# A change to a kernel

A Trainium2 kernel in Tile for eight cores. Each change is traced through the code before it is run; then its result is given, and at the end why.

## The inputs

From the reference program:

~~~python
kernel_name = 'mk_flamingo_gated_d1_seqx_r4_180e52'
~~~

The reference program's inputs, by name, type and shape, before any split over the cores:

~~~text
x: bfloat16 [8, 512, 256]
ctx_768: bfloat16 [8, 512, 192]
g_xattn: bfloat16 [1]
g_ffn: bfloat16 [1]
L0_xattn_Wq: bfloat16 [256, 256]
L0_xattn_Wk: bfloat16 [256, 192]
L0_xattn_Wv: bfloat16 [256, 192]
L0_xattn_Wo: bfloat16 [256, 256]
L0_xattn_bo: bfloat16 [256]
L0_ffn_router_ln_scale: bfloat16 [256]
L0_ffn_router_ln_bias: bfloat16 [256]
L0_ffn_router_w: bfloat16 [8, 256]
L0_ffn_router_b: bfloat16 [8]
L0_ffn_expert_ln_scale: bfloat16 [8, 256]
L0_ffn_expert_ln_bias: bfloat16 [8, 256]
L0_ffn_w1: bfloat16 [8, 1024, 256]
L0_ffn_b1: bfloat16 [8, 1024]
L0_ffn_w2: bfloat16 [8, 256, 1024]
L0_ffn_b2: bfloat16 [8, 256]
~~~

## The kernel

This version passes the check below.

~~~python
import contextlib
import concourse.bass as bass
import concourse.tile as tile
from concourse import mybir
from concourse.libnrt import PhysicalAddress, logical_to_physical_core_id
from concourse.replica_groups import get_dma_mask_from_physical
ACT = mybir.ActivationFunctionType
ALU = mybir.AluOpType
AX = mybir.AxisListType
BF = mybir.dt.bfloat16
F16 = mybir.dt.float16
F32 = mybir.dt.float32
I32 = mybir.dt.int32
U32 = mybir.dt.uint32
ENG = mybir.EngineType
PSUM = bass.MemoryType.PSUM
GROUPS = [list(range(8))]
S8 = ("core_a", "core_b", "hbm")
def input_shard_spec():
    return {
        "x": (S8, None, None),
        "ctx_768": (S8, None, None),
        "L0_ffn_expert_ln_scale": (S8, None),
        "L0_ffn_expert_ln_bias": (S8, None),
        "L0_ffn_w1": (S8, None, None),
        "L0_ffn_b1": (S8, None),
        "L0_ffn_w2": (S8, None, None),
        "L0_ffn_b2": (S8, None),
    }
def kernel(tc, ins, outs):
    nc = tc.nc
    out = outs[0][:]
    ins = {k: a[:] for k, a in ins.items()}
    v, g, s, pe, sp = nc.vector, nc.gpsimd, nc.scalar, nc.tensor, nc.sync
    with (
        tc.tile_pool(name="const", bufs=1) as cp,
        tc.tile_pool(name="work", bufs=1) as wp,
        tc.tile_pool(name="wt", bufs=1) as wtp,
    ):
        x_sb = cp.tile([128, 4, 256], BF, name="x_sb")
        ctx_sb = cp.tile([128, 4, 192], BF, name="ctx_sb")
        wq_sb = cp.tile([128, 2, 256], BF, name="wq_sb")
        wk_sb = cp.tile([128, 2, 192], BF, name="wk_sb")
        wv_sb = cp.tile([128, 2, 192], BF, name="wv_sb")
        wo_sb = cp.tile([128, 2, 256], BF, name="wo_sb")
        w1_sb = cp.tile([128, 8, 256], BF, name="w1_sb")
        w2_sb = cp.tile([128, 2, 1024], BF, name="w2_sb")
        ident = cp.tile([128, 128], BF, name="ident")
        nident = cp.tile([128, 128], BF, name="nident")
        tri = cp.tile([128, 128], BF, name="tri")
        ones = cp.tile([128, 128], BF, name="ones")
        zz = cp.tile([128, 512], BF, name="zz")
        mhalf = cp.tile([128, 4], F32, name="mhalf")
        vec = cp.tile([14, 128], BF, name="vec")
        vecr = cp.tile([6, 128], BF, name="vecr")
        g2 = cp.tile([128, 2], BF, name="g2")
        bo_sb = cp.tile([1, 256], BF, name="bo_sb")
        rw_sb = cp.tile([8, 256], BF, name="rw_sb")
        rb_bc = cp.tile([128, 8], BF, name="rb_bc")
        iota = cp.tile([128, 1025], F16, name="iota")
        iota32 = cp.tile([128, 1025], I32, name="iota32")
        ap = tc.alloc_tile_pool(name="attn", bufs=1)
        vaug = ap.tile([128, 4, 4, 65], BF, name="vaug")
        kT = [ap.tile([128, 512], BF, name=f"kT{p}") for p in range(2)]
        qT = [ap.tile([128, 512], BF, name=f"qT{h}") for h in range(4)]
        mine1 = wtp.tile([128, 2062], BF, name="mine1")
        mine2 = wtp.tile([128, 2048], BF, name="mine2")
        wall1 = wtp.tile([128, 8, 2062], BF, name="wall1")
        wall2 = wtp.tile([128, 8, 2048], BF, name="wall2")
        yes = [wp.tile([128, 2, 512], BF, name=f"ye{j}") for j in range(2)]
        rec = [nc.dram_tensor(f"slot_records{j}", [1024, 2], F32)[:] for j in range(8)]
        manual = contextlib.ExitStack()
        manual.enter_context(tc.manual_schedule(engines={ENG.PE, ENG.Activation, ENG.DVE, ENG.Pool, ENG.SP}))
        sp.dma_start(x_sb[:], ins["x"][0].rearrange("(p i) d -> p i d", i=4))
        s.dma_start(ctx_sb[:], ins["ctx_768"][0].rearrange("(p i) d -> p i d", i=4))
        sp.dma_start(wk_sb[:], ins["L0_xattn_Wk"].rearrange("(e p) d -> p e d", p=128))
        s.dma_start(wq_sb[:], ins["L0_xattn_Wq"].rearrange("(e p) d -> p e d", p=128))
        sp.dma_start(w1_sb[:], ins["L0_ffn_w1"][0].rearrange("(t p) d -> p t d", p=128))
        s.dma_start(wv_sb[:], ins["L0_xattn_Wv"].rearrange("(e p) d -> p e d", p=128))
        sp.dma_start(w2_sb[:], ins["L0_ffn_w2"][0].rearrange("(t p) h -> p t h", p=128))
        sp.dma_start(g2[:, 0:1], ins["g_xattn"].unsqueeze(0).to_broadcast([128, 1]))
        sp.dma_start(g2[:, 1:2], ins["g_ffn"].unsqueeze(0).to_broadcast([128, 1]))
        sp.dma_start(bo_sb[:], ins["L0_xattn_bo"].unsqueeze(0))
        sp.dma_start(wo_sb[:], ins["L0_xattn_Wo"].rearrange("(e p) d -> p e d", p=128))
        sp.dma_start(rw_sb[:], ins["L0_ffn_router_w"])
        sp.dma_start(rb_bc[:], ins["L0_ffn_router_b"].unsqueeze(0).to_broadcast([128, 8]))
        v.memset(zz[:], 0.0)
        for t in rec:
            sp.dma_start(t.rearrange("(q s) w -> q (s w)", q=16), zz[0:16, 0:256].bitcast(F32))
        v.memset(ident[:], 0.0)
        g.affine_select(out=ident[:], in_=ident[:], compare_op=ALU.not_equal, fill=1.0, base=0, pattern=[[-1, 128]], channel_multiplier=1)
        for off, n, src in (
            (0, 8, ins["L0_ffn_b1"][0]),
            (8, 2, ins["L0_ffn_expert_ln_scale"][0]),
            (10, 2, ins["L0_ffn_expert_ln_bias"][0]),
            (12, 2, ins["L0_ffn_b2"][0]),
        ):
            g.dma_start(vec[off : off + n, :], src.rearrange("(r c) -> r c", c=128))
        v.memset(mhalf[:], -0.5)
        for h in range(4):
            o = 64 - h % 2 * 64
            v.memset(qT[h][o : o + 64, :], 0.0)
        class Norm:
            def __init__(self, src, eps, one_plus, name):
                self.src, self.eps, self.op = src, eps, one_plus
                self.st = wp.tile([128, 4, 6], F32, name=name + "_st")
                self.mv = wp.tile([128, 4, 2], F32, name=name + "_mv")
                self.ve = wp.tile([128, 4], F32, name=name + "_ve")
                self.rs = wp.tile([128, 4], F32, name=name + "_rs")
                self.mr = wp.tile([128, 4], F32, name=name + "_mr")
            def stats(self, j):
                p = slice(2 * j, 2 * j + 2)
                for i in (2 * j, 2 * j + 1):
                    v.bn_stats(out=self.st[:, i, :], in_=self.src(i))
                for i in (2 * j, 2 * j + 1):
                    v.bn_aggr(out=self.mv[:, i, :], in_=self.st[:, i, :])
                v.tensor_scalar(out=self.ve[:, p], in0=self.mv[:, p, 1], scalar1=self.op, scalar2=self.eps, op0=ALU.mult, op1=ALU.add)
                g.tensor_tensor(out=self.rs[:, p], in0=self.ve[:, p], in1=mhalf[:, p], op=ALU.pow)
        with (
            tc.tile_pool(name="ps_x1", bufs=2, space=PSUM) as ps_x1,
            tc.tile_pool(name="ps_b", bufs=3, space=PSUM) as ps_b,
            tc.tile_pool(name="ps_c", bufs=3, space=PSUM) as ps_c,
        ):
            def B():
                return ps_b.tile([128, 512], F32, name="pb")
            def C():
                return ps_c.tile([128, 512], F32, name="pc")
            def as_bf(t):
                return t[:].bitcast(BF)
            def transpose_pair(src, dst, j, alloc=C):
                t = as_bf(alloc())
                for k in range(2):
                    for i in range(2):
                        pe.transpose(t[:, k * 256 + i * 128 : k * 256 + (i + 1) * 128], src[:, 2 * j + i, k * 128 : (k + 1) * 128], ident[:])
                v.tensor_copy(dst[:, :, j * 256 : (j + 1) * 256], t[:, 0:512].rearrange("p (k t) -> p k t", k=2))
            def sq_weight(src, name, copy, alloc=C):
                w = ap.tile([128, 2, 256], BF, name=name)
                t = as_bf(alloc())
                for k in range(2):
                    for e in range(2):
                        pe.transpose(t[:, (k * 2 + e) * 128 : (k * 2 + e + 1) * 128], src[:, e, k * 128 : (k + 1) * 128], ident[:])
                copy(w[:].rearrange("p k e -> p (k e)"), t[:, 0:512])
                return w
            def kv_weight(src, name, copy):
                w = ap.tile([96, 2, 256], BF, name=name)
                t = as_bf(C())
                for k in range(2):
                    for e in range(2):
                        pe.transpose(t[0:96, (k * 2 + e) * 128 : (k * 2 + e + 1) * 128], src[:, e, k * 96 : (k + 1) * 96], ident[:])
                copy(w[:].rearrange("p k e -> p (k e)"), t[0:96, 0:512])
                return w
            def warm(n, t):
                for _ in range(n):
                    pe.matmul(t[:], lhsT=zz[:, 0:128], rhs=zz[:], start=True, stop=True)
            def own_w1(k, copy):
                t = as_bf(C())
                for h in range(8):
                    pe.transpose(t[:, h * 128 : (h + 1) * 128], w1_sb[:, h, k * 128 : (k + 1) * 128], ident[:])
                copy(mine1[:, k * 1024 : (k + 1) * 1024], t)
            def pair_mm(p, wT, xT, alloc):
                m = alloc()
                for k in range(2):
                    pe.matmul(m[:], lhsT=wT[:, k, p * 128 : (p + 1) * 128], rhs=xT[:, k, :], start=k == 0, stop=k == 1)
                return m
            def head_copy(copy, dst, m, h):
                o = h % 2 * 64
                copy(dst[h][o : o + 64, :], m[o : o + 64, :])
            early = B()
            warm(4, early)
            x1 = wp.tile([128, 4, 256], F32, name="x1")
            xp1 = [ps_x1.tile([128, 512], F32, name="px") for _ in range(2)]
            for j in range(2):
                pe.matmul(xp1[j][:], lhsT=ident[:], rhs=x_sb[:, 2 * j : 2 * j + 2, :], start=True, stop=True)
            xn = ap.tile([128, 4, 256], BF, name="xn")
            n1 = Norm(lambda i: x_sb[:, i, :], 1e-5, 1.0, "ln1")
            n1.stats(0)
            n1.stats(1)
            for off, src in ((0, ins["L0_ffn_router_ln_scale"]), (2, ins["L0_ffn_router_ln_bias"]), (4, ins["L0_xattn_bo"])):
                g.dma_start(vecr[off : off + 2, :], src.rearrange("(r c) -> r c", c=128))
            cT = ap.tile([96, 2, 512], BF, name="cT")
            t = as_bf(C())
            for k in range(2):
                for i in range(4):
                    pe.transpose(t[0:96, k * 512 + i * 128 : k * 512 + (i + 1) * 128], ctx_sb[:, i, k * 96 : (k + 1) * 96], ident[:])
            for k in range(2):
                s.copy(cT[:, k, :], t[0:96, k * 512 : (k + 1) * 512])
            wkT = kv_weight(wk_sb, "wkT", s.copy)
            wqT = sq_weight(wq_sb, "wqT", s.copy, B)
            for i in range(4):
                v.tensor_scalar(out=xn[:, i, :], in0=x_sb[:, i, :], scalar1=n1.mv[:, i, 0:1], scalar2=n1.rs[:, i : i + 1], op0=ALU.subtract, op1=ALU.mult)
            xT = ap.tile([128, 2, 512], BF, name="xT")
            transpose_pair(xn, xT, 0)
            transpose_pair(xn, xT, 1)
            tokid = cp.tile([128, 4], I32, name="tokid")
            bot = ap.tile([128, 256], BF, name="bot")
            coll = contextlib.ExitStack()
            cc = coll.enter_context(tc.collective(replica_groups=GROUPS, shared_outs=[wall1[:], wall2[:]], sems=2))
            tg = cp.tile([128, 2], F32, name="tg")
            on = ap.tile([128, 4, 4, 64], BF, name="on")
            onv = on[:].rearrange("p i h d -> p i (h d)")
            oT = ap.tile([128, 2, 512], BF, name="oT")
            pT = [ap.tile([128, 4, 512], BF, name=f"pT{h}") for h in range(4)]
            rs = wp.tile([128, 4, 4], F32, name="rs")
            def probs(h, kt):
                sc = B()
                pe.matmul(sc[:], lhsT=kT[h // 2][:, kt * 128 : (kt + 1) * 128], rhs=qT[h][:], start=True, stop=True)
                s.activation(pT[h][:, kt, :], sc[:], ACT.Exp, scale=0.125)
            def probs_half(h, kt, j):
                sc = B()
                for u in range(2):
                    pe.matmul(sc[:, u * 256 : (u + 1) * 256], lhsT=kT[h // 2][:, (kt + u) * 128 : (kt + u + 1) * 128], rhs=qT[h][:, j * 256 : (j + 1) * 256], start=True, stop=True)
                s.activation(pT[h][:, kt : kt + 2, j * 256 : (j + 1) * 256], sc[:].rearrange("p (u t) -> p u t", u=2), ACT.Exp, scale=0.125)
            os = {}
            def values(h, lo=0, hi=4, alloc=C):
                o = os[h, lo] = alloc()
                for i in range(lo, hi):
                    for kt in range(4):
                        pe.matmul(o[:, i * 65 : (i + 1) * 65], lhsT=pT[h][:, kt, i * 128 : (i + 1) * 128], rhs=vaug[:, kt, h, :], start=kt == 0, stop=kt == 3)
            def normalise(h, lo=0, hi=4):
                n = hi - lo
                ov = os[h, lo][:, lo * 65 : hi * 65].rearrange("p (i d) -> p i d", i=n)
                v.reciprocal(rs[:, h, lo:hi], ov[:, :, 64])
                v.scalar_tensor_tensor(out=on[:, lo:hi, h, :], in0=ov[:, :, 0:64], scalar=tg[:, 0:1], in1=rs[:, h, lo:hi].unsqueeze(2).to_broadcast([128, n, 64]), op0=ALU.mult, op1=ALU.mult)
            def heads_to_rows(k, lo=0, hi=4):
                t = as_bf(C())
                for i in range(lo, hi):
                    pe.transpose(t[:, i * 128 : (i + 1) * 128], onv[:, i, k * 128 : (k + 1) * 128], ident[:])
                v.tensor_copy(oT[:, k, lo * 128 : hi * 128], t[:, lo * 128 : hi * 128])
            def own_w2(hh, copy):
                t = as_bf(C())
                for h in range(4):
                    for k in range(2):
                        pe.transpose(t[:, (h * 2 + k) * 128 : (h * 2 + k + 1) * 128], w2_sb[:, k, (hh * 4 + h) * 128 : (hh * 4 + h + 1) * 128], ident[:])
                copy(mine2[:, hh * 1024 : (hh + 1) * 1024], t)
            def project_v(i):
                m = C()
                for j in range(2):
                    for k in range(2):
                        pe.matmul(m[:, j * 256 : (j + 1) * 256], lhsT=cT[:, k, (i + j) * 128 : (i + j + 1) * 128], rhs=wvT[:, k, :], start=k == 0, stop=k == 1)
                v.tensor_copy(vaug[:, i : i + 2, :, 0:64], m[:].rearrange("p (j h d) -> p j h d", j=2, h=4))
            def x1_of(i):
                return xp1[i // 2][:, (i % 2) * 256 : (i % 2 + 1) * 256]
            def project_bias():
                for j in range(2):
                    pe.matmul(xp1[j][:], lhsT=ones[:], rhs=bot[:].unsqueeze(1).to_broadcast([128, 2, 256]), start=False, stop=True, skip_group_check=True)
            def project_o(k, j):
                for i in (2 * j, 2 * j + 1):
                    pe.matmul(x1_of(i), lhsT=oT[:, k, i * 128 : (i + 1) * 128], rhs=woT[:, k, :], start=False, stop=True, skip_group_check=True)
            def router_bias():
                for k in range(2):
                    pe.matmul(lps[0][:, 0:32].rearrange("p (i e) -> p i e", i=4), lhsT=bob[:, k : k + 1].to_broadcast([128, 128]), rhs=rwc[:, k : k + 1, :].to_broadcast([128, 4, 8]), start=k == 0, stop=True, skip_group_check=True)
            def router_o(k, j):
                for i in (2 * j, 2 * j + 1):
                    pe.matmul(lps[0][:, i * 8 : (i + 1) * 8], lhsT=oT[:, k, i * 128 : (i + 1) * 128], rhs=wor[:, k, :], start=False, stop=True, skip_group_check=True)
            mk = [pair_mm(0, wkT, cT, B)]
            s.copy(kT[0][:], mk[0][:])
            mq = [pair_mm(0, wqT, xT, B)]
            head_copy(s.copy, qT, mq[0], 0)
            own_w1(0, v.tensor_copy)
            head_copy(v.tensor_copy, qT, mq[0], 1)
            probs(0, 0)
            own_w1(1, v.tensor_copy)
            t = as_bf(C())
            pe.transpose(t[:, 0:14], vec[:], ident[0:14, 0:14])
            v.tensor_copy(mine1[:, 2048:2062], t[:, 0:14])
            i1 = cc.remote_dma_broadcast_einops(wall1[:], mine1[:], remote_sem=cc.sems[0], repeat="R p f -> S p R f")
            g.memset(vaug[:, :, :, 64], 1.0)
            probs(0, 1)
            mk.append(pair_mm(1, wkT, cT, C))
            v.tensor_copy(kT[1][:], mk[1][:])
            probs(0, 2)
            mq.append(pair_mm(1, wqT, xT, C))
            head_copy(v.tensor_copy, qT, mq[1], 2)
            probs(0, 3)
            own_w2(0, v.tensor_copy)
            s.activation(tg[:], g2[:], ACT.Tanh)
            probs(1, 0)
            wvT = kv_weight(wv_sb, "wvT", v.tensor_copy)
            head_copy(s.copy, qT, mq[1], 3)
            probs(1, 1)
            own_w2(1, s.copy)
            i2 = cc.remote_dma_broadcast_einops(wall2[:], mine2[:], remote_sem=cc.sems[1], repeat="R p f -> S p R f")
            v.memset(ones[:], 1.0)
            v.memset(tri[:], 0.0)
            g.affine_select(out=tri[:], in_=tri[:], compare_op=ALU.is_ge, fill=1.0, base=0, pattern=[[-1, 128]], channel_multiplier=1)
            probs(1, 2)
            project_v(0)
            probs(1, 3)
            project_v(2)
            rps = as_bf(C())
            for k in range(2):
                pe.transpose(rps[:, k * 8 : (k + 1) * 8], rw_sb[:, k * 128 : (k + 1) * 128], ident[0:8, 0:8])
            pe.transpose(rps[:, 16:22], vecr[:], ident[0:6, 0:6])
            rv = cp.tile([128, 22], F32, name="rv")
            rwm = cp.tile([128, 2, 8], F32, name="rwm")
            rvb = cp.tile([128, 22], BF, name="rvb")
            rwb = cp.tile([128, 2, 8], BF, name="rwb")
            bob = cp.tile([128, 2], BF, name="bob")
            std1 = wp.tile([128, 4], F32, name="std1")
            v.tensor_copy(rv[:], rps[:, 0:22])
            for k in range(2):
                g.tensor_scalar(out=rwm[:, k, :], in0=rv[:, k * 8 : (k + 1) * 8], scalar1=rv[:, 16 + k : 17 + k], scalar2=None, op0=ALU.mult)
            g.tensor_copy(rwb[:], rwm[:])
            g.tensor_copy(rvb[:], rv[:])
            g.tensor_scalar(out=bob[:], in0=rv[:, 20:22], scalar1=tg[:, 0:1], scalar2=None, op0=ALU.mult)
            g.tensor_tensor(out=std1[:], in0=n1.ve[:], in1=n1.rs[:], op=ALU.mult)
            g.memset(bot[:], 0.0)
            g.tensor_scalar(out=bot[0:1, :], in0=bo_sb[:], scalar1=tg[0:1, 0:1], scalar2=None, op0=ALU.mult)
            g.iota(iota32[:], pattern=[[1, 1025]], base=0, channel_multiplier=0)
            g.tensor_copy(iota[:], iota32[:])
            g.iota(tokid[:], pattern=[[128, 4]], base=0, channel_multiplier=1)
            for a in yes:
                g.memset(a[:], 0.0)
            probs(2, 0)
            probs(2, 1)
            values(0)
            normalise(0)
            woT = sq_weight(wo_sb, "woT", v.tensor_copy)
            probs(2, 2)
            values(1)
            normalise(1)
            probs(2, 3)
            rwc = cp.tile([128, 2, 8], BF, name="rwc")
            wor = cp.tile([128, 2, 8], BF, name="wor")
            rb = cp.tile([128, 8], F32, name="rb")
            lgx = wp.tile([128, 4, 8], F32, name="lgx")
            rmp = C()
            for k in range(2):
                pe.matmul(rmp[:, 0:8], lhsT=ones[:], rhs=rwb[:, k, :], start=k == 0, stop=k == 1)
            for k in range(2):
                pe.matmul(rmp[:, 8:16], lhsT=rvb[:, 18 + k : 19 + k].to_broadcast([128, 128]), rhs=rvb[:, k * 8 : (k + 1) * 8], start=k == 0, stop=k == 1)
            v.scalar_tensor_tensor(out=rwc[:], in0=rmp[:, 0:8].unsqueeze(1).to_broadcast([128, 2, 8]), scalar=-1.0 / 256, in1=rwm[:], op0=ALU.mult, op1=ALU.add)
            v.tensor_tensor(out=rb[:], in0=rmp[:, 8:16], in1=rb_bc[:], op=ALU.add)
            probs_half(3, 0, 0)
            heads_to_rows(0)
            probs_half(3, 2, 0)
            wop = C()
            for k in range(2):
                for c in range(2):
                    pe.matmul(wop[:, k * 8 : (k + 1) * 8], lhsT=wo_sb[:, c, k * 128 : (k + 1) * 128], rhs=rwc[:, c, :], start=c == 0, stop=c == 1)
            for i in range(4):
                for k in range(2):
                    pe.matmul(wop[:, 16 + i * 8 : 24 + i * 8], lhsT=xT[:, k, i * 128 : (i + 1) * 128], rhs=rwc[:, k, :], start=k == 0, stop=k == 1)
            v.tensor_copy(wor[:].rearrange("p k e -> p (k e)"), wop[:, 0:16])
            v.tensor_tensor(out=lgx[:], in0=wop[:, 16:48].rearrange("p (i e) -> p i e", i=4), in1=std1[:].unsqueeze(2).to_broadcast([128, 4, 8]), op=ALU.mult)
            probs_half(3, 0, 1)
            values(2)
            normalise(2)
            probs_half(3, 2, 1)
            wtmp = wp.tile([128, 1], F32, name="wtmp")
            s.activation(wtmp[:], pT[3][:, 3, 511:512], ACT.Gelu)
            lps = [B()]
            values(3, 0, 2, B)
            normalise(3, 0, 2)
            project_bias()
            values(3, 2, 4, B)
            normalise(3, 2, 4)
            for j in range(2):
                project_o(0, j)
            heads_to_rows(1, 0, 2)
            heads_to_rows(1, 2, 4)
            router_bias()
            for j in range(2):
                router_o(0, j)
            for j in range(2):
                project_o(1, j)
            for j in range(2):
                router_o(1, j)
            idle = B()
            warm(6, idle)
            z = wp.tile([128, 4, 256], BF, name="z")
            n2 = Norm(x1_of, 1e-5 * 1e-6, 1.0 + 1e-6, "ln2")
            raw = wp.tile([128, 4, 8], F32, name="raw")
            lg = wp.tile([128, 4, 8], F32, name="lg")
            m8 = wp.tile([128, 4, 8], F32, name="m8")
            ix = wp.tile([128, 4, 8], U32, name="ix")
            ixf = wp.tile([128, 4, 2], F32, name="ixf")
            eq = wp.tile([128, 2, 4, 8], BF, name="eq")
            mask = wp.tile([128, 4, 8], BF, name="mask")
            dl = wp.tile([128, 4], F32, name="dl")
            th = wp.tile([128, 4], F32, name="th")
            ci = wp.tile([1, 16], I32, name="ci")
            good = wp.tile([1, 1], I32, name="good")
            cnt = wp.tile([128, 8], F32, name="cnt")
            base = wp.tile([128, 9], F32, name="base")
            q1 = wp.tile([128, 4, 8], F32, name="q1")
            pos = wp.tile([128, 4, 8], F32, name="pos")
            ok = wp.tile([128, 16], F32, name="ok")
            okb = wp.tile([128, 16], BF, name="okb")
            okm = wp.tile([128, 1], BF, name="okm")
            def apply(j):
                p = slice(2 * j, 2 * j + 2)
                v.scalar_tensor_tensor(out=n2.mr[:, p], in0=n2.mv[:, p, 0], scalar=-1.0, in1=n2.rs[:, p], op0=ALU.mult, op1=ALU.mult)
                for i in (2 * j, 2 * j + 1):
                    s.activation(z[:, i, :], x1_of(i), ACT.Identity, scale=n2.rs[:, i : i + 1], bias=n2.mr[:, i : i + 1])
            def logits(j):
                p = slice(2 * j, 2 * j + 2)
                v.tensor_tensor(out=raw[:, p, :], in0=lps[0][:, j * 16 : j * 16 + 16].rearrange("p (i e) -> p i e", i=2), in1=lgx[:, p, :], op=ALU.add)
            def top2(j):
                p, tiles = slice(2 * j, 2 * j + 2), (2 * j, 2 * j + 1)
                for i in tiles:
                    v.scalar_tensor_tensor(out=lg[:, i, :], in0=raw[:, i, :], scalar=n2.rs[:, i : i + 1], in1=rb[:], op0=ALU.mult, op1=ALU.add)
                for i in tiles:
                    v.max(m8[:, i, :], lg[:, i, :])
                for i in tiles:
                    v.max_index(ix[:, i, :], m8[:, i, :], lg[:, i, :])
                v.tensor_copy(ixf[:, p, :], ix[:, p, 0:2])
                for r in range(2):
                    v.tensor_tensor(out=eq[:, r, p], in0=iota[:, 0:8].unsqueeze(1).to_broadcast([128, 2, 8]), in1=ixf[:, p, r : r + 1].to_broadcast([128, 2, 8]), op=ALU.is_equal)
                v.tensor_tensor(out=mask[:, p, :], in0=eq[:, 0, p], in1=eq[:, 1, p], op=ALU.add)
            def keep_x1():
                for j in range(2):
                    s.copy(x1[:, 2 * j : 2 * j + 2, :].rearrange("p i d -> p (i d)"), xp1[j][:])
            def counts():
                cps = C()
                pps = C()
                for i in range(4):
                    pe.matmul(cps[:, 0:8], lhsT=ones[:], rhs=mask[:, i, :], start=i == 0, stop=i == 3)
                pe.matmul(pps[:, 0:32], lhsT=tri[:], rhs=mask[:].rearrange("p i e -> p (i e)"), start=True, stop=True)
                for i in range(3):
                    n = 3 - i
                    pe.matmul(pps[:, (i + 1) * 8 : 32].rearrange("p (i e) -> p i e", e=8), lhsT=ones[:], rhs=mask[:, i : i + 1, :].to_broadcast([128, n, 8]), start=False, stop=True, skip_group_check=True)
                v.tensor_scalar(out=ci[:, 0:8], in0=cps[0:1, 0:8], scalar1=1.0, scalar2=None, op0=ALU.max)
                v.scalar_tensor_tensor(out=q1[:], in0=pps[:, 0:32].rearrange("p (i e) -> p i e", e=8), scalar=1.0, in1=mask[:], op0=ALU.add, op1=ALU.mult)
                v.tensor_copy(cnt[:], cps[:, 0:8])
                v.memset(base[:, 0:1], 0.0)
                v.tensor_tensor_scan(out=base[:, 1:9], data0=ones[:, 0:8], data1=cnt[:], initial=0.0, op0=ALU.mult, op1=ALU.add)
                v.tensor_copy(ci[:, 8:16], base[0:1, 0:8])
                v.tensor_copy(pos[:].rearrange("p i e -> p (i e)"), pps[:, 0:32])
                v.tensor_tensor(out=dl[:], in0=m8[:, :, 1], in1=m8[:, :, 0], op=ALU.subtract)
                s.activation(th[:], dl[:], ACT.Tanh, scale=0.5)
            rsv = rs[:].rearrange("p h i -> p (h i)")
            g.tensor_scalar(out=ok[:], in0=rsv, scalar1=2.0**-60, scalar2=None, op0=ALU.is_ge)
            g.tensor_scalar(out=okb[:], in0=rsv, scalar1=2.0**60, scalar2=None, op0=ALU.is_le)
            g.tensor_tensor(out=okb[:], in0=ok[:], in1=okb[:], op=ALU.mult)
            n2.stats(0)
            n2.stats(1)
            v.tensor_reduce(out=okm[:], in_=okb[:], axis=AX.X, op=ALU.min)
            okp = C()
            pe.matmul(okp[:, 0:1], lhsT=ones[:], rhs=okm[:], start=True, stop=True)
            warm(3, idle)
            logits(0)
            logits(1)
            v.tensor_scalar(out=good[:], in0=okp[0:1, 0:1], scalar1=1.0, scalar2=None, op0=ALU.max)
            apply(0)
            top2(0)
            apply(1)
            top2(1)
            keep_x1()
            flag = nc.values_load(good[0:1, 0:1], engines=[ENG.PE, ENG.Activation, ENG.DVE, ENG.Pool], min_val=1, max_val=128,
                                  skip_runtime_bounds_check_because="a count of 128 partitions, at least 1")
            with tc.If(flag < 128):
                negmax = wp.tile([128, 512], BF, name="negmax")
                mx = wp.tile([128, 4], BF, name="mx")
                v.memset(negmax[:], 0.0)
                v.memset(nident[:], 0.0)
                g.affine_select(out=nident[:], in_=nident[:], compare_op=ALU.not_equal, fill=-1.0, base=0, pattern=[[-1, 128]], channel_multiplier=1)
                for h in range(4):
                    for i in range(4):
                        m = B()
                        pe.matmul(m[:], lhsT=qT[h][:, i * 128 : (i + 1) * 128], rhs=kT[h // 2][:], start=True, stop=True)
                        v.tensor_reduce(out=mx[:, i : i + 1], in_=m[:], axis=AX.X, op=ALU.max)
                    nm = C()
                    for i in range(4):
                        pe.matmul(nm[:, i * 128 : (i + 1) * 128], lhsT=mx[:, i : i + 1].to_broadcast([128, 128]), rhs=nident[:], start=True, stop=True)
                    s.copy(negmax[0:1, :], nm[0:1, :])
                    for kt in range(4):
                        m = B()
                        pe.matmul(m[:], lhsT=kT[h // 2][:, kt * 128 : (kt + 1) * 128], rhs=qT[h][:], start=True, stop=False)
                        pe.matmul(m[:], lhsT=ones[:], rhs=negmax[:], start=False, stop=True)
                        s.activation(pT[h][:, kt, :], m[:], ACT.Exp, scale=0.125)
                    values(h)
                    normalise(h)
                xp1[:] = [ps_x1.tile([128, 512], F32, name="px") for _ in range(2)]
                lps[0] = B()
                for j in range(2):
                    pe.matmul(xp1[j][:], lhsT=ident[:], rhs=x_sb[:, 2 * j : 2 * j + 2, :], start=True, stop=True)
                project_bias()
                router_bias()
                for k in range(2):
                    heads_to_rows(k)
                    for j in range(2):
                        project_o(k, j)
                        router_o(k, j)
                for j in range(2):
                    n2.stats(j)
                    logits(j)
                    apply(j)
                    top2(j)
                keep_x1()
                s.activation(wtmp[:], pT[3][:, 3, 511:512], ACT.Gelu)
            counts()
            warm(3, C())
            cc.wait_inc(cc.sems[0], i1, acquire=[wall1[:]])
            cc.wait_inc(cc.sems[1], i2, acquire=[wall2[:]])
            coll.close()
        ap.release()
        nv = {}
        def load_counts(a, b):
            _, vals = nc.values_load_multi_w_load_instructions(
                ci[0:1, a:b], engines=[ENG.PE, ENG.Activation, ENG.DVE], min_val=1, max_val=512,
                skip_runtime_bounds_check_because="a count of 512 tokens, at least 1")
            for e, val in zip(range(a, b), vals):
                for q in (v, pe, s):
                    q.move_shape([q.shape_register(e)], [[(1, val)]])
        pgT = wp.tile([128, 8, 512], BF, name="pgT")
        yT = wp.tile([128, 2, 1536], BF, name="yT")
        y = wp.tile([128, 8, 256], BF, name="y")
        every = [wp.tile([128, 8, 256], BF, name=f"every{i}") for i in range(4)]
        wv32 = wp.tile([128, 8, 14], F32, name="wv32")
        slot = wp.tile([128, 2, 4], F32, name="slot")
        with (
            tc.tile_pool(name="hid", bufs=2, reuse_waits="tile") as hp,
            tc.tile_pool(name="sel", bufs=3, reuse_waits="tile") as selp,
            tc.tile_pool(name="ps_x", bufs=2, space=PSUM, reuse_waits="tile") as ps_x,
            tc.tile_pool(name="ps_h", bufs=3, space=PSUM, reuse_waits="tile") as ps_h,
            tc.tile_pool(name="ps_y", bufs=2, space=PSUM, reuse_waits="tile") as ps_y,
            tc.tile_pool(name="ps_g", bufs=1, space=PSUM, reuse_waits="tile") as ps_g,
        ):
            P, xg, hid, xp, yp = {}, {}, {}, {}, {}
            def dyn(q, ap_, e):
                return ap_.shape_from_register(q.shape_register(e))
            def select(e):
                P[e] = selp.tile([128, 4, 512], BF, name="P")
                for i in range(4):
                    v.tensor_scalar(out=dyn(v, P[e][:, i, :], e), in0=dyn(v, iota[:, 1:513], e), scalar1=q1[:, i, e : e + 1], scalar2=None, op0=ALU.is_equal)
            def dispatch(e, k, i):
                if i == 0:
                    xp[e, k] = ps_x.tile([128, 512], F32, name="xp")
                pe.matmul(dyn(pe, xp[e, k][:], e), lhsT=z[:, i, k * 128 : (k + 1) * 128], rhs=dyn(pe, P[e][:, i, :], e), start=i == 0, stop=i == 3)
            def gathered(e, k):
                if k == 0:
                    xg[e] = selp.tile([128, 2, 512], BF, name="xg")
                v.tensor_scalar(out=dyn(v, xg[e][:, k, :], e), in0=dyn(v, xp[e, k][:], e), scalar1=wv32[:, e, 8 + k : 9 + k], scalar2=wv32[:, e, 10 + k : 11 + k], op0=ALU.mult, op1=ALU.add)
            def first(e, h):
                if h == 0:
                    hid[e] = hp.tile([128, 8, 512], BF, name="hT")
                m = ps_h.tile([128, 512], F32, name="hp")
                for k in range(2):
                    pe.matmul(dyn(pe, m[:], e), lhsT=wall1[:, e, k * 1024 + h * 128 : k * 1024 + (h + 1) * 128], rhs=dyn(pe, xg[e][:, k, :], e), start=k == 0, stop=k == 1)
                s.activation(dyn(s, hid[e][:, h, :], e), dyn(s, m[:], e), ACT.Gelu, bias=wv32[:, e, h : h + 1])
            def second(e, k, h):
                if h == 0:
                    yp[e, k] = ps_y.tile([128, 512], F32, name="yp")
                pe.matmul(dyn(pe, yp[e, k][:], e), lhsT=wall2[:, e, h * 256 + k * 128 : h * 256 + (k + 1) * 128], rhs=dyn(pe, hid[e][:, h, :], e), start=h == 0, stop=h == 7)
            def biased(e, k):
                v.tensor_scalar(out=dyn(v, yes[e % 2][:, k, :], e), in0=dyn(v, yp[e, k][:], e), scalar1=wv32[:, e, 12 + k : 13 + k], scalar2=None, op0=ALU.add)
            def pack(e, k):
                v.tensor_copy(yT[:, k, bass.ds(bv[e], 512)], yes[e % 2][:, k, :])
            pay = wp.tile([128, 2, 4, 2], F32, name="pay")
            slotu = wp.tile([128, 2, 4], U32, name="slotu")
            sg = wp.tile([128, 8, 2], F32, name="sg")
            sg8 = wp.tile([128, 8, 8, 2], F32, name="sg8")
            def record_slots():
                pb = wp.tile([128, 4, 8], F32, name="pb")
                t8 = wp.tile([128, 2, 4, 8], F32, name="t8")
                v.tensor_tensor(out=pb[:], in0=pos[:], in1=base[:, 0:8].unsqueeze(1).to_broadcast([128, 4, 8]), op=ALU.add)
                v.tensor_tensor(out=t8[:], in0=pb[:].unsqueeze(1).to_broadcast([128, 2, 4, 8]), in1=eq[:], op=ALU.mult)
                v.tensor_reduce(out=slot[:], in_=t8[:], axis=AX.X, op=ALU.add)
                v.tensor_copy(slotu[:], slot[:])
                for r in range(2):
                    g.tensor_copy(pay[:, r, :, 0], tokid[:])
                    v.tensor_scalar(out=pay[:, r, :, 1], in0=th[:], scalar1=0.5 if r else -0.5, scalar2=0.5, op0=ALU.mult, op1=ALU.add)
                for r in range(2):
                    for i in range(4):
                        g.indirect_dma_start(rec[r * 4 + i], bass.IndirectOffsetOnAxis(ap=slotu[:, r, i : i + 1], axis=0), pay[:, r, i, :], None)
                for j, t in enumerate(rec):
                    sp.dma_start(sg8[:, j], t.rearrange("(c p) w -> p c w", p=128))
            def gather_records():
                v.tensor_reduce(out=sg[:], in_=sg8[:].rearrange("p j c w -> p c w j"), axis=AX.X, op=ALU.add)
            def combine_cols(c):
                v.tensor_scalar(out=pgT[:, c, :], in0=iota[:, 0:512], scalar1=sg[:, c, 0:1], scalar2=sg[:, c, 1:2], op0=ALU.is_equal, op1=ALU.mult)
            load_counts(0, 1)
            select(0)
            v.tensor_copy(wv32[:], wall1[:, :, 2048:2062])
            load_counts(1, 4)
            select(1)
            for k in range(2):
                for i in range(4):
                    dispatch(0, k, i)
            gathered(0, 0)
            gathered(0, 1)
            select(2)
            for e in range(8):
                for h in range(8):
                    first(e, h)
                    k = h // 4
                    if e > 0:
                        second(e - 1, k, h % 4 * 2)
                        second(e - 1, k, h % 4 * 2 + 1)
                        if e < 6:
                            dispatch(e + 2, k, h % 4)
                    else:
                        for i in range(2):
                            dispatch(1 + k, h % 4 // 2, h % 2 * 2 + i)
                    if 5 <= e < 7 and h % 2:
                        if e == 5 and h == 1:
                            gather_records()
                        combine_cols((e - 5) * 4 + h // 2)
                    if h % 4 == 3:
                        if e > 0:
                            biased(e - 1, k)
                            if e < 6:
                                gathered(e + 2, k)
                        else:
                            gathered(1 + k, 0)
                            gathered(1 + k, 1)
                            if k == 0:
                                select(3)
                                record_slots()
                    if h == 0 and 0 < e < 5:
                        select(e + 3)
                if e > 0:
                    for k in range(2):
                        pack(e - 1, k)
                if e == 0:
                    load_counts(4, 8)
                    _, bv = nc.values_load_multi_w_load_instructions(
                        ci[0:1, 8:16], engines=[ENG.DVE], min_val=0, max_val=1024,
                        skip_runtime_bounds_check_because="a prefix sum of counts that add up to 1024")
            for k in range(2):
                for h in range(8):
                    second(7, k, h)
                biased(7, k)
                pack(7, k)
        res = wp.tile([128, 4, 256], BF, name="res")
        with (
            tc.tile_pool(name="ps_ty", bufs=4, space=PSUM, reuse_waits="tile") as ps_ty,
            tc.tile_pool(name="ps_o", bufs=4, space=PSUM, reuse_waits="tile") as ps_o,
        ):
            op = [ps_o.tile([128, 256], F32, name="op") for _ in range(4)]
            def rows_of(k):
                for p in range(2):
                    t = as_bf(ps_ty.tile([128, 512], F32, name="ty"))
                    for c in range(4):
                        pe.transpose(t[:, c * 128 : (c + 1) * 128], yT[:, k, (p * 4 + c) * 128 : (p * 4 + c + 1) * 128], ident[:])
                    (s.copy if p else v.tensor_copy)(y[:, p * 4 : p * 4 + 4, k * 128 : (k + 1) * 128], t[:, 0:512].rearrange("p (c d) -> p c d", c=4))
            def combine(i, lo, hi):
                for c in range(8):
                    pe.matmul(op[i][:, lo:hi], lhsT=pgT[:, c, i * 128 : (i + 1) * 128], rhs=y[:, c, lo:hi], start=c == 0, stop=c == 7)
                if hi == 256:
                    v.scalar_tensor_tensor(out=res[:, i, :], in0=op[i][:], scalar=tg[:, 1:2], in1=x1[:, i, :], op0=ALU.mult, op1=ALU.add)
            rows_of(0)
            combine(0, 0, 128)
            rows_of(1)
            combine(1, 0, 128)
            combine(0, 128, 256)
            combine(1, 128, 256)
            combine(2, 0, 256)
            combine(3, 0, 256)
            manual.close()
            by_tile = out.rearrange("b (p i) d -> i p b d", i=4)
            with tc.collective(replica_groups=GROUPS, shared_outs=[t[:] for t in every], sems=4) as cc:
                for arm in tc.SwitchCoreId([ENG.Pool, ENG.SP], n=128):
                    rank = arm.logical % 8
                    chip = arm.logical - rank
                    phys = [logical_to_physical_core_id(chip + r, arm.node_id_4) for r in range(8)]
                    masks = [get_dma_mask_from_physical(phys[r], phys[0]) for r in range(1, 8)]
                    if rank:
                        to = PhysicalAddress.from_phys(phys[0], node_id=arm.node_id_4)
                        for i in range(4):
                            cc.remote_dma(every[i][:, rank, :], res[:, i, :], remote_sem=cc.sems[i],
                                          pid=to.pnc, routing_id=to.rid, dma_engine_mask=masks[rank - 1])
                    else:
                        cc.wait_entry_barrier(synchronizes=[t[:] for t in every])
                        for i in range(4):
                            sp.dma_start(by_tile[i][:, 0, :], res[:, i, :])
                            cc.wait_inc(cc.sems[i], sum(m.bit_count() for m in masks), acquire=[every[i][:]])
                            sp.dma_start(by_tile[i][:, 1:8, :], every[i][:, 1:8, :])
~~~

## The check

Each version is built for the chip and then run in the instruction-level simulator with its race detector on. The run must end, and the outputs must be finite and agree with the reference within bounds. A version can fail by a data race, a semaphore race, a deadlock, NaN or inf, wrong values, a read of memory that it has not written, or a refusal by the build. The simulator fills memory that was never written with NaN and refuses most reads of bytes that still belong to an earlier tile. Tile gives a tile its slot at its first write; tiles of one tag take their slots in the order in which the code first writes them, while other ready work may be reordered; a deadlock over slots is found when the kernel is built.

## Change 1, to the kernel above

~~~diff
--- before.py
+++ after.py
@@ -369,6 +369,7 @@
             idle = B()
             warm(6, idle)
             z = wp.tile([128, 4, 256], BF, name="z")
+            wv32 = wp.tile([128, 8, 14], F32, name="wv32")
             n2 = Norm(x1_of, 1e-5 * 1e-6, 1.0 + 1e-6, "ln2")
             raw = wp.tile([128, 4, 8], F32, name="raw")
             lg = wp.tile([128, 4, 8], F32, name="lg")
@@ -381,33 +382,45 @@
             th = wp.tile([128, 4], F32, name="th")
             ci = wp.tile([1, 16], I32, name="ci")
             good = wp.tile([1, 1], I32, name="good")
-            cnt = wp.tile([128, 8], F32, name="cnt")
+            cp40 = wp.tile([128, 40], F32, name="cp40")
             base = wp.tile([128, 9], F32, name="base")
             q1 = wp.tile([128, 4, 8], F32, name="q1")
-            pos = wp.tile([128, 4, 8], F32, name="pos")
             ok = wp.tile([128, 16], F32, name="ok")
             okb = wp.tile([128, 16], BF, name="okb")
             okm = wp.tile([128, 1], BF, name="okm")
-            def apply(j):
+            def mean_rstd(j):
                 p = slice(2 * j, 2 * j + 2)
                 v.scalar_tensor_tensor(out=n2.mr[:, p], in0=n2.mv[:, p, 0], scalar=-1.0, in1=n2.rs[:, p], op0=ALU.mult, op1=ALU.mult)
+            def apply(j):
                 for i in (2 * j, 2 * j + 1):
                     s.activation(z[:, i, :], x1_of(i), ACT.Identity, scale=n2.rs[:, i : i + 1], bias=n2.mr[:, i : i + 1])
             def logits(j):
                 p = slice(2 * j, 2 * j + 2)
                 v.tensor_tensor(out=raw[:, p, :], in0=lps[0][:, j * 16 : j * 16 + 16].rearrange("p (i e) -> p i e", i=2), in1=lgx[:, p, :], op=ALU.add)
-            def top2(j):
-                p, tiles = slice(2 * j, 2 * j + 2), (2 * j, 2 * j + 1)
-                for i in tiles:
+            def scale_logits(j):
+                for i in (2 * j, 2 * j + 1):
                     v.scalar_tensor_tensor(out=lg[:, i, :], in0=raw[:, i, :], scalar=n2.rs[:, i : i + 1], in1=rb[:], op0=ALU.mult, op1=ALU.add)
-                for i in tiles:
+            def top2():
+                scale_logits(0)
+                for i in range(2):
                     v.max(m8[:, i, :], lg[:, i, :])
-                for i in tiles:
+                mean_rstd(1)
+                scale_logits(1)
+                for i in range(2):
                     v.max_index(ix[:, i, :], m8[:, i, :], lg[:, i, :])
-                v.tensor_copy(ixf[:, p, :], ix[:, p, 0:2])
-                for r in range(2):
-                    v.tensor_tensor(out=eq[:, r, p], in0=iota[:, 0:8].unsqueeze(1).to_broadcast([128, 2, 8]), in1=ixf[:, p, r : r + 1].to_broadcast([128, 2, 8]), op=ALU.is_equal)
-                v.tensor_tensor(out=mask[:, p, :], in0=eq[:, 0, p], in1=eq[:, 1, p], op=ALU.add)
+                for i in range(2, 4):
+                    v.max(m8[:, i, :], lg[:, i, :])
+                v.tensor_copy(ixf[:, 0:2, :], ix[:, 0:2, 0:2])
+                for i in range(2, 4):
+                    v.max_index(ix[:, i, :], m8[:, i, :], lg[:, i, :])
+                for j in range(2):
+                    p = slice(2 * j, 2 * j + 2)
+                    if j:
+                        v.tensor_copy(ixf[:, p, :], ix[:, p, 0:2])
+                        v.tensor_tensor(out=mask[:, 0:2, :], in0=eq[:, 0, 0:2], in1=eq[:, 1, 0:2], op=ALU.add)
+                    for r in range(2):
+                        v.tensor_tensor(out=eq[:, r, p], in0=iota[:, 0:8].unsqueeze(1).to_broadcast([128, 2, 8]), in1=ixf[:, p, r : r + 1].to_broadcast([128, 2, 8]), op=ALU.is_equal)
+                v.tensor_tensor(out=mask[:, 2:4, :], in0=eq[:, 0, 2:4], in1=eq[:, 1, 2:4], op=ALU.add)
             def keep_x1():
                 for j in range(2):
                     s.copy(x1[:, 2 * j : 2 * j + 2, :].rearrange("p i d -> p (i d)"), xp1[j][:])
@@ -422,19 +435,16 @@
                     pe.matmul(pps[:, (i + 1) * 8 : 32].rearrange("p (i e) -> p i e", e=8), lhsT=ones[:], rhs=mask[:, i : i + 1, :].to_broadcast([128, n, 8]), start=False, stop=True, skip_group_check=True)
                 v.tensor_scalar(out=ci[:, 0:8], in0=cps[0:1, 0:8], scalar1=1.0, scalar2=None, op0=ALU.max)
                 v.scalar_tensor_tensor(out=q1[:], in0=pps[:, 0:32].rearrange("p (i e) -> p i e", e=8), scalar=1.0, in1=mask[:], op0=ALU.add, op1=ALU.mult)
-                v.tensor_copy(cnt[:], cps[:, 0:8])
-                v.memset(base[:, 0:1], 0.0)
-                v.tensor_tensor_scan(out=base[:, 1:9], data0=ones[:, 0:8], data1=cnt[:], initial=0.0, op0=ALU.mult, op1=ALU.add)
-                v.tensor_copy(ci[:, 8:16], base[0:1, 0:8])
-                v.tensor_copy(pos[:].rearrange("p i e -> p (i e)"), pps[:, 0:32])
-                v.tensor_tensor(out=dl[:], in0=m8[:, :, 1], in1=m8[:, :, 0], op=ALU.subtract)
-                s.activation(th[:], dl[:], ACT.Tanh, scale=0.5)
+                v.tensor_copy(cp40[:, 0:32], pps[:, 0:32])
+                v.tensor_copy(cp40[:, 32:40], cps[:, 0:8])
             rsv = rs[:].rearrange("p h i -> p (h i)")
             g.tensor_scalar(out=ok[:], in0=rsv, scalar1=2.0**-60, scalar2=None, op0=ALU.is_ge)
             g.tensor_scalar(out=okb[:], in0=rsv, scalar1=2.0**60, scalar2=None, op0=ALU.is_le)
             g.tensor_tensor(out=okb[:], in0=ok[:], in1=okb[:], op=ALU.mult)
             n2.stats(0)
             n2.stats(1)
+            cc.wait_inc(cc.sems[0], i1, acquire=[wall1[:]])
+            v.tensor_copy(wv32[:], wall1[:, :, 2048:2062])
             v.tensor_reduce(out=okm[:], in_=okb[:], axis=AX.X, op=ALU.min)
             okp = C()
             pe.matmul(okp[:, 0:1], lhsT=ones[:], rhs=okm[:], start=True, stop=True)
@@ -442,11 +452,10 @@
             logits(0)
             logits(1)
             v.tensor_scalar(out=good[:], in0=okp[0:1, 0:1], scalar1=1.0, scalar2=None, op0=ALU.max)
+            mean_rstd(0)
             apply(0)
-            top2(0)
+            top2()
             apply(1)
-            top2(1)
-            keep_x1()
             flag = nc.values_load(good[0:1, 0:1], engines=[ENG.PE, ENG.Activation, ENG.DVE, ENG.Pool], min_val=1, max_val=128,
                                   skip_runtime_bounds_check_because="a count of 128 partitions, at least 1")
             with tc.If(flag < 128):
@@ -471,7 +480,6 @@
                         s.activation(pT[h][:, kt, :], m[:], ACT.Exp, scale=0.125)
                     values(h)
                     normalise(h)
-                xp1[:] = [ps_x1.tile([128, 512], F32, name="px") for _ in range(2)]
                 lps[0] = B()
                 for j in range(2):
                     pe.matmul(xp1[j][:], lhsT=ident[:], rhs=x_sb[:, 2 * j : 2 * j + 2, :], start=True, stop=True)
@@ -485,29 +493,27 @@
                 for j in range(2):
                     n2.stats(j)
                     logits(j)
+                mean_rstd(0)
+                top2()
+                for j in range(2):
                     apply(j)
-                    top2(j)
-                keep_x1()
                 s.activation(wtmp[:], pT[3][:, 3, 511:512], ACT.Gelu)
             counts()
-            warm(3, C())
-            cc.wait_inc(cc.sems[0], i1, acquire=[wall1[:]])
+            keep_x1()
             cc.wait_inc(cc.sems[1], i2, acquire=[wall2[:]])
             coll.close()
         ap.release()
         nv = {}
-        def load_counts(a, b):
+        def load_counts(q, engine, a, b):
             _, vals = nc.values_load_multi_w_load_instructions(
-                ci[0:1, a:b], engines=[ENG.PE, ENG.Activation, ENG.DVE], min_val=1, max_val=512,
+                ci[0:1, a:b], engines=[engine], min_val=1, max_val=512,
                 skip_runtime_bounds_check_because="a count of 512 tokens, at least 1")
             for e, val in zip(range(a, b), vals):
-                for q in (v, pe, s):
-                    q.move_shape([q.shape_register(e)], [[(1, val)]])
+                q.move_shape([q.shape_register(e)], [[(1, val)]])
         pgT = wp.tile([128, 8, 512], BF, name="pgT")
         yT = wp.tile([128, 2, 1536], BF, name="yT")
         y = wp.tile([128, 8, 256], BF, name="y")
         every = [wp.tile([128, 8, 256], BF, name=f"every{i}") for i in range(4)]
-        wv32 = wp.tile([128, 8, 14], F32, name="wv32")
         slot = wp.tile([128, 2, 4], F32, name="slot")
         with (
             tc.tile_pool(name="hid", bufs=2, reuse_waits="tile") as hp,
@@ -552,9 +558,14 @@
             sg = wp.tile([128, 8, 2], F32, name="sg")
             sg8 = wp.tile([128, 8, 8, 2], F32, name="sg8")
             def record_slots():
+                v.memset(base[:, 0:1], 0.0)
+                v.tensor_tensor_scan(out=base[:, 1:9], data0=ones[:, 0:8], data1=cp40[:, 32:40], initial=0.0, op0=ALU.mult, op1=ALU.add)
+                v.tensor_tensor(out=dl[:], in0=m8[:, :, 1], in1=m8[:, :, 0], op=ALU.subtract)
+                s.activation(th[:], dl[:], ACT.Tanh, scale=0.5)
+                v.tensor_copy(ci[:, 8:16], base[0:1, 0:8])
                 pb = wp.tile([128, 4, 8], F32, name="pb")
                 t8 = wp.tile([128, 2, 4, 8], F32, name="t8")
-                v.tensor_tensor(out=pb[:], in0=pos[:], in1=base[:, 0:8].unsqueeze(1).to_broadcast([128, 4, 8]), op=ALU.add)
+                v.tensor_tensor(out=pb[:], in0=cp40[:, 0:32].rearrange("p (i e) -> p i e", e=8), in1=base[:, 0:8].unsqueeze(1).to_broadcast([128, 4, 8]), op=ALU.add)
                 v.tensor_tensor(out=t8[:], in0=pb[:].unsqueeze(1).to_broadcast([128, 2, 4, 8]), in1=eq[:], op=ALU.mult)
                 v.tensor_reduce(out=slot[:], in_=t8[:], axis=AX.X, op=ALU.add)
                 v.tensor_copy(slotu[:], slot[:])
@@ -570,16 +581,17 @@
                 v.tensor_reduce(out=sg[:], in_=sg8[:].rearrange("p j c w -> p c w j"), axis=AX.X, op=ALU.add)
             def combine_cols(c):
                 v.tensor_scalar(out=pgT[:, c, :], in0=iota[:, 0:512], scalar1=sg[:, c, 0:1], scalar2=sg[:, c, 1:2], op0=ALU.is_equal, op1=ALU.mult)
-            load_counts(0, 1)
+            load_counts(v, ENG.DVE, 0, 1)
+            load_counts(pe, ENG.PE, 0, 8)
+            load_counts(s, ENG.Activation, 0, 8)
             select(0)
-            v.tensor_copy(wv32[:], wall1[:, :, 2048:2062])
-            load_counts(1, 4)
-            select(1)
+            load_counts(v, ENG.DVE, 1, 4)
             for k in range(2):
                 for i in range(4):
                     dispatch(0, k, i)
             gathered(0, 0)
             gathered(0, 1)
+            select(1)
             select(2)
             for e in range(8):
                 for h in range(8):
@@ -614,7 +626,7 @@
                     for k in range(2):
                         pack(e - 1, k)
                 if e == 0:
-                    load_counts(4, 8)
+                    load_counts(v, ENG.DVE, 4, 8)
                     _, bv = nc.values_load_multi_w_load_instructions(
                         ci[0:1, 8:16], engines=[ENG.DVE], min_val=0, max_val=1024,
                         skip_runtime_bounds_check_because="a prefix sum of counts that add up to 1024")
~~~

### Trace

1. The hunks, in order.
 - `wv32` (wp, [128,8,14] F32) is declared earlier.
 - `cnt` and `pos` become `cp40` [128,40] F32. `apply` is split into `mean_rstd` and `apply`, and `top2` becomes one interleaved function over four tiles.
 - In `counts` the prefix scan, `ci[:, 8:16]`, `dl` and `th` go out, and two copies into `cp40` come in.
 - The wait on `cc.sems[0]` and the `wv32` copy move to just after `n2.stats(1)`.
 - The calls before the `If` are reordered, and `keep_x1()` leaves that place.
 - Inside the `If`, the new `px` tiles and `keep_x1` go, and the calls are reordered. After it, `warm(3, C())` goes and `keep_x1()` follows `counts()`.
 - `load_counts` takes one engine. The old `wv32` line goes.
 - `record_slots` takes over the scan, `dl`, `th` and `ci[:, 8:16]`, and reads `cp40`.
 - The head of the expert loop has new loads, with `select(1)` after `gathered(0, 1)`. The last load is DVE only.

2. Names. `cnt` was read only by the scan, which now reads `cp40[:, 32:40]`. `pos` was read only by `pb`, which now reads `cp40[:, 0:32]` as (4, 8). `v.tensor_copy(cp40[:, 0:32], pps[:, 0:32])` and the copy from `cps[:, 0:8]` write all 40 columns. `dl`, `th`, `base` and `eq` are Python names at kernel level, so `record_slots` finds them. No stale name is left.

3. Space. `cnt` and `pos` held 32 + 128 = 160 bytes, and `cp40` holds 160. `wv32` is 448 bytes, declared once instead of elsewhere in the same pool. Growth while `attn` is alive is at most 448 bytes. Rough sizes are const 25 KiB, work 50, wt 72 and attn 39, near 186 KiB against the roughly 208 KiB the Trainium skill gives as usable. The margin is far above 5 KiB.

4. `top2` by hand. `logits(0)` and `logits(1)` fill `raw` for tiles 0..3 first.
 - `scale_logits(0)` writes `lg` 0,1; `max` writes `m8` 0,1; `mean_rstd(1)` writes `mr` 2:4; `scale_logits(1)` writes `lg` 2,3.
 - `max_index` fills `ix` 0,1; `max` fills `m8` 2,3; `ixf[:, 0:2]` copies `ix` 0,1; `max_index` fills `ix` 2,3.
 - Loop j=0: no copy, `eq[:, 0, 0:2]` and `eq[:, 1, 0:2]`. Loop j=1: `ixf` 2:4, `mask` 0:2 from the `eq` just written, then `eq` 2:4. After the loop comes `mask` 2:4.
 Every read follows its write. The Trainium skill warns that consecutive VectorE instructions do not make a read-after-write safe by themselves; these are tile accesses, and Tile tracks them and emits the waits. Closed.

5. `apply`. Is `n2.mr` written before Activation reads it? Before the `If`, `mean_rstd(0)` precedes `apply(0)`, and `mean_rstd(1)` sits inside `top2()`, which precedes `apply(1)`. In the `If`, `mean_rstd(0)`, then `top2()`, then `apply(0)` and `apply(1)`. Both halves are covered, after the `n2.stats(j)` that rewrites `n2.rs`.

6. The early wait. Can `cc.wait_inc(cc.sems[0], i1, ...)` block something that a peer needs? Each core issues `i1` after the `mine1` copies and `i2` after `own_w2(1, s.copy)`, both well ahead in the code. No send of this collective stands behind the new wait. The Pool `pow` of `n2.stats(1)` also stands before it. Later work that may be held up (`okm`, `okp`, the flag, the `If`) is local to the core. So a slow peer delays this core but does not depend on it in return. The old wait on the same semaphore is deleted, leaving one wait per semaphore, each with its own count `i1` or `i2`. Neither a cycle nor a shared increment appears.

7. Who orders the `wv32` copy after the remote write? The wait names `acquire=[wall1[:]]`, and the DVE copy follows in code, reading columns 2048:2062. These were filled in `mine1[:, 2048:2062]` before the broadcast of all 2062 columns. It reads bf16 and writes F32 in SBUF, legal for VectorE. `coll.close()` comes later, but the final collective too reads `every[i]` after an acquire and before its close. The first users, `gathered(0, 0)` and `first(0, 0)`, come far later.

8. `xp1` in the `If`. Does the old tile still belong to the kernel? Nothing allocates another `px`, and `keep_x1()` after `counts()` reads it inside the PSUM `with`, so it is live. The rewrite is `pe.matmul(xp1[j][:], lhsT=ident[:], ..., start=True, ...)` over all 128 partitions and 512 columns, one whole bank per j. By the Trainium skill a first matmul clears the written-bits of its bank over the quadrants it writes, here all four, and overwrites. Then `project_bias` and `project_o` add with `start=False`. No residue of the bad sum remains.

9. Can that rewrite collide with an earlier reader? `n2.stats` on DVE and `apply(0)`, `apply(1)` on Activation read `xp1` before the branch. These are tracked accesses to the same tile, and the bank-level tracker serialises engines. With the branch not taken, `keep_x1` copies the first sum; taken, the second. `z` then comes from the same sum as `x1`. Closed.

10. PSUM release. `keep_x1` on Activation is now the last reader of `px`. The expert pools' tiles take 2 + 3 + 2 = 7 banks, so `dispatch(0, 0, 0)` or another first write may need that bank. The tile release depends on all accessors, so PE waits for Activation. Activation runs `keep_x1` before its own `load_counts` and needs no expert result. No circle.

11. Registers. PE and Activation load `ci` 0..7 in one call; DVE loads 0, then 1..3, then 4..7. `ci[:, 0:8]` is written in `counts`. `select(0)` needs DVE register 0; `select(1)`, `select(2)` and `select(3)` need 1..3; `select(4)` runs at e=1, h=0, after `load_counts(v, ENG.DVE, 4, 8)` at the end of e=0. Eight values in one call on one engine equals the size of the existing `bv` load. All `dyn` uses find a filled register on their own engine.

12. `ci[:, 8:16]`. At e=0, h=3, `record_slots()` runs `memset` on `base[:, 0:1]`, the scan into 1:9, then the copy of 0:8 to `ci`. `bv` is loaded at the end of e=0, and `pack(0, k)` uses it at the end of e=1. Written before read.

13. Slots and queue order. PE runs `dispatch(0, 0)` and `dispatch(0, 1)` into the two `xp` slots. DVE runs `select(0)`, `gathered(0, 0)`, `gathered(0, 1)`, `select(1)`, `select(2)`. Nothing in `dispatch(0)` needs P1, so the move is free. At e=0, h=0 PE runs `first(0, 0)`, then `dispatch(1, 0, 0)` needing P1 and the freed `xp`. `select(3)` takes the slot of P0, whose readers finished before `gathered(0, 1)`. No cycle. At the last trip e=7 the tail is unchanged.

14. The new Activation work: `th` after the Gelu of `first(0, 3)` waits for `dl`, which waits in DVE order for `gathered(1, 0)`, `gathered(1, 1)` and `select(3)`. `gathered(1, ...)` needs PE through `dispatch(1, 1, 3)` at h=3. PE may use three `hp` banks, and `first(0, 3)` needs the Gelu of h=0, ahead of `th` on Activation. So PE reaches that dispatch, DVE reaches `dl`, and `th` runs. `pay` on DVE then waits for `th`, which needs nothing further from DVE. Closed.

15. Weighing. No fault is met in the printed lines. The riskiest new access is the DVE read of `wall1` before the branch, closed by `cc.wait_inc(cc.sems[0], i1, acquire=[wall1[:]])` directly above it. Next is the in-place rewrite of `xp1`, closed by its `start=True`. How the builder treats a wait this early in the collective is not printed; the visible order gives no cycle. The forecast is a pass.

Verdict before the run: it passes the check (chance of passing: 88 in 100).

### Result

The version passed the check.

## Why change 1 passed

A near version read memory that it had not written, or went out of bounds:

~~~text
concourse.bass_interp.WorkerFailure: Worker process crashed during simulation: 2 (exit code 1), 3 (exit code 1), 4 (exit code 1), 6 (exit code 1)
Worker 2 raised RuntimeError: Attempt to read data for psum tensor px_897 (id: 92) accessed memory that's potentially conflicting with
- px_193 (line 171, id: 2)
(The other workers' errors are in this exception's `raised`, and on stderr.)
~~~

From that version to this one:

~~~diff
--- before.py
+++ after.py
@@ -481,5 +481,4 @@
                     values(h)
                     normalise(h)
-                xp1[:] = [ps_x1.tile([128, 512], F32, name="px") for _ in range(2)]
                 lps[0] = B()
                 for j in range(2):
~~~

The place that could break is `keep_x1()`, now called once, after the `If` and `counts()`. It reads `xp1`, a Python list, and Python runs the body of the `If` while the kernel is being built, whichever way the branch goes at run time. A list entry replaced inside the `If` therefore names the new tile for every later line.

The near version kept `xp1[:] = [ps_x1.tile([128, 512], F32, name="px") for _ in range(2)]` in the branch. Its `keep_x1()` read new `px` tiles that only the branch's matmuls write. With two `px` slots they reuse the old banks. With the branch not taken, those bytes still hold the first tiles. The message says this: a read of `px_897` met memory of `px_193`. That the branch was skipped is likely; the message does not state it.

Deleting the line makes both paths use the same two tiles. `lhsT=ident[:], ..., start=True` rewrites each whole bank, and the Trainium skill says such a first matmul clears the written-bits and overwrites.

The original kernel kept the line safely: `keep_x1()` ran before the `If` on the old tiles and inside it on the new, with no read of `xp1` after the join. `lps[0] = B()` stays harmless, as no line after the join reads `lps`. The deciding rule comes from the code and the message.

On a chip. No chip run of this version is shown, and a pass in the simulator leaves that open.

The trace in hindsight. The forecast was right. Steps 8 and 9 decided it: no new `px` exists, and "With the branch not taken, `keep_x1` copies the first sum; taken, the second." Recounted: 160 bytes on both sides of `cp40`, 448 for `wv32`, 7 PSUM banks for the expert pools' tiles, and DVE loads of 0, 1 to 3 and 4 to 7 all agree. Step 15 left open how an early wait is treated. By default `cc.wait_inc` executes nothing and holds no engine. This core's later accesses of `wall1` wait, first of all the DVE copy into `wv32` (and the DVE work queued behind it), then the matmuls of `first`; the pass is consistent with that. Step 15 ranked the `xp1` rewrite second, although the near version failed on a read through `xp1`, of a new tile that the list then named. No step rested on left-out lines.

To carry over. When a read is moved from inside a runtime `If` to after it, check that the name it uses is bound to the same tile on both paths, and that each path writes that tile.
